# A change to a kernel

A Trainium2 kernel in raw Bass. Each change is traced through the code before it is run; then its result is given, and at the end why.

## The inputs

From the reference program:

~~~python
kernel_name = 'mk_hybrid_d1_jaxref_r4_156df9'
~~~

The reference program's inputs, by name, type and shape:

~~~text
L0_attn_a_x: float32 [2, 2048, 256]
L0_attn_a_Wq: float32 [16, 256, 16]
L0_attn_a_Wk: float32 [16, 256, 16]
L0_attn_a_Wv: float32 [16, 256, 16]
L0_attn_b_in_proj_w: float32 [8, 1024, 256]
L0_attn_b_conv_w: float32 [8, 512, 1, 4]
L0_attn_b_conv_b: float32 [8, 512]
L0_attn_b_out_proj_w: float32 [8, 256, 512]
L0_attn_b_router_w1: float32 [128, 256]
L0_attn_b_router_w2: float32 [8, 128]
L0_ffn_weight: float32 [256, 256]
~~~

## The kernel

This version passes the check below. Parts that the changes do not touch are left out, as marked.

~~~python
from contextlib import ExitStack
import numpy as np
import concourse.bass as bass
from concourse import mybir
F32 = mybir.dt.float32
F32R = mybir.dt.float32r
BF16 = mybir.dt.bfloat16
ALU = mybir.AluOpType
ACT = mybir.ActivationFunctionType
AX = mybir.AxisListType
P = 128
BATCH, SEQ, EMB = 2, 2048, 256
TOK = BATCH * SEQ
TILES = TOK // P
SBLK = TOK // 512
KC = EMB // P
HEADS, DH = 16, 16
GRP = 4
# ... lines 19 to 21 left out
EXPERTS, INNER, TAPS, RH = 8, 512, 4, 128
CCH = INNER // P
EPS = 1e-5
SCORE_SCALE = float(DH) ** -0.5
NEG = -1e30
SPLIT_Q = (0, 0, 0, 1, 1, 2)
SPLIT_K = (0, 1, 2, 0, 1, 0)
QK_ROWS = DH * len(SPLIT_Q)
MAX_ROWS = 3 * GRP
S_ROWS = QK_ROWS + MAX_ROWS
# ... lines 32 to 37 left out
class Chain:
    def __init__(self, eng, sem, base=0):
        self.eng, self.sem, self.base, self.n = eng, sem, base, 0
    def __call__(self, ins):
        ins.then_inc(self.sem, 1)
        self.n += 1
        self.eng.wait_ge(self.sem, self.base + self.n)
# ... lines 45 to 50 left out
class Norm:
    def __init__(self, env, name, sb, ps, used=None, per=1, outputs=None):
        sem = env["sem"]
        self.used, self.per = used, per
        self.env, self.res, self.outputs = env, env["res"], outputs
# ... lines 56 to 58 left out
        self.eps, self.nhalf, self.threehalf, self.power = (sb("n_" + n, [P, 4]) for n in ("eps", "nhalf", "threehalf", "power"))
# ... lines 60 to 63 left out
        self.ps_t = ps("ps_t", [P, KC, 512])
# ... lines 65 to 67 left out
        self.high_done_s, self.low_done_s, self.set_s = sem(name + "_high"), sem(name + "_low"), sem(name + "_set")
# ... lines 69 to 73 left out
        for buf, value in ((self.eps, EPS), (self.nhalf, -0.5), (self.threehalf, 1.5), (self.power, -0.5)):
            pool.memset(buf[:], value).then_inc(self.set_s, 1)
        pool.wait_ge(self.set_s, 4)
    def root_of(self, pool, i, j):
        link = Chain(pool, self.root_chain_s, i * 6)
# ... lines 79 to 86 left out
        pool.tensor_tensor(self.rstd[:, j], y, sq, ALU.mult).then_inc(self.root_done_s, 1)
    def norm(self, dve, i, j):
        link = Chain(dve, self.var_chain_s, i * 6)
        st = self.stats[:, j]
        for t in range(4):
            ins = dve.bn_stats(st[:, t], self.res[:, i * 4 + t, :])
        link(ins)
        even, odd = st[:, :, 1], st[:, :, 4]
        mean, var, tmp = self.mean[:, j], self.var[:, j], self.tmp[:, j]
        link(dve.tensor_tensor(mean, even, odd, ALU.add))
        link(dve.tensor_scalar(mean, mean, 0.5, None, ALU.mult))
        link(dve.tensor_tensor(tmp, even, odd, ALU.subtract))
        link(dve.scalar_tensor_tensor(out=tmp, in0=tmp, scalar=0.25, in1=tmp, op0=ALU.mult, op1=ALU.mult))
        link(dve.tensor_tensor(var, st[:, :, 2], st[:, :, 5], ALU.add))
        dve.scalar_tensor_tensor(out=var, in0=var, scalar=1.0 / EMB, in1=tmp, op0=ALU.mult, op1=ALU.add)\
           .then_inc(self.var_ready_s, 1)
    def apply(self, dve, i, j):
        dve.wait_ge(self.root_done_s, i + 1)
        dve.wait_ge(self.transposed_s, i + 1)
        for t in range(4):
# ... lines 107 to 112 stand in the diff
        for c in range(KC):
            for t in range(4):
                ins = pe.transpose(self.ps_t[:, c, t * P:(t + 1) * P], self.xn[:, j, t, c * P:(c + 1) * P],
                                   self.env["ident"][:])
        ins.then_inc(self.transposed_s, 1)
    def high(self, act, i, j):
# ... lines 119 to 121 left out
        act.activation(self.hi(i, j), self.ps_t[:], ACT.Copy).then_inc(self.high_done_s, 1)
    def low(self, dve, i, j):
        dve.wait_ge(self.high_done_s, i + 1)
        dve.tensor_tensor(self.lo(i, j), self.ps_t[:], self.hi(i, j).bitcast(F32), ALU.subtract)\
# ... lines 126 to 132 stand in the diff
        def ps(name, shape):
            return ctx.enter_context(nc.psum_tensor("pj_" + name, shape, F32))
# ... lines 135 to 172 stand in the diff
                act.wait_ge(loaded_w, 48)
                act.activation(w_hi[:], w_raw[:], ACT.Copy).then_inc(w_hi_done, 1)
                norm.high(act, 0, 0)
                def step(i, p, left):
                    if left > 0:
                        norm.high(act, i + 1, 1 - p)
                    act.wait_ge(stored[p], (i - p) * 32 + 64)
                    for j in range(4):
                        act.wait_ge(projected, i * 6 + j + 1 + 12)
                        act.activation(part[:, p, j, 0], ps_p[:, j], ACT.Copy).then_inc(first_done, 1)
                    for j in range(2):
                        act.wait_ge(projected, i * 6 + j + 5 + 12)
                        act.activation(v_all[:, bass.ds(i * 4 + 2 * j, 2), :, :].rearrange("p a h d -> p (a h d)"),
                                       ps_p[:, 4 + j], ACT.Copy).then_inc(v_done, 1)
                    for j in range(4):
                        act.wait_ge(rest_done, i * 4 + j + 1 + 4)
                        act.activation(part[:, p, j, 1], rest[:, j], ACT.Copy).then_inc(mid_done, 1)
                pipeline(act, step)
            @block.gpsimd
            def _(pool):
                pool.sem_inc(low_done, 4)
                norm.constants(pool)
                for i in range(3):
                    norm.root_of(pool, i, i % 2)
                def step(i, p, left):
                    if left > 2:
                        norm.root_of(pool, i + 3, 1 - p)
                    for j in range(4):
                        pool.wait_ge(mid_done, i * 4 + j + 1)
                        pool.tensor_tensor(part[:, p, j, 2], rest[:, j], part[:, p, j, 1], ALU.subtract)\
                            .then_inc(low_done, 1)
                pipeline(pool, step)
# ... lines 205 to 219 stand in the diff
                    if left > 0:
                        norm.low(dve, i + 1, 1 - p)
                    for j in range(4):
                        dve.wait_ge(first_done, i * 4 + j + 1)
                        dve.wait_ge(low_done, i * 4 + j + 1)
                        dve.tensor_tensor(rest[:, j], ps_p[:, j], part[:, p, j, 0], ALU.subtract).then_inc(rest_done, 1)
# ... lines 226 to 231 stand in the diff
                pe.sem_inc(norm.low_done_s, 1)
                pe.sem_inc(projected, 12)
                pe.wait_ge(loaded_c, env["const_dmas"] * 16)
                norm.turn(pe, 0, 0)
                pe.wait_ge(w_lo_done, 1)
                def step(i, p, left):
# ... lines 238 to 251 left out
                    for j in range(2):
                        pe.wait_ge(v_done, i * 2 + j + 1)
                        for t in range(2):
                            n = 0
                            tok = slice((2 * j + t) * P, (2 * j + t + 1) * P)
                            for c in range(KC):
                                for a, b in ((hi, w_hi), (lo, w_hi), (hi, w_lo)):
                                    ins = pe.matmul(ps_p[:, 4 + j, t * EMB:(t + 1) * EMB], a[:, c, tok], b[:, 2, c],
                                                    start=(n == 0), stop=(n == 3 * KC - 1))
# ... lines 261 to 266 stand in the diff
def max_stream():
    out = []
    for b, q in attention_blocks():
        block = [("max", b, q, qt, pair, ch) for qt in range(4) for pair in range(GRP // 2) for ch in range(q + 1)]
# ... lines 271 to 273 left out
    out, wait = [], 0
    for step, last in steps_of_max:
# ... lines 276 to 297 left out
    order = []
    for x, (b, q, u) in enumerate(tiles):
        mine = ahead[x]
        cut = 1
# ... lines 302 to 312 left out
def phase_attention(nc, env, qk_parts, max_rows):
    with ExitStack() as ctx:
        def sb(name, shape, dt=F32):
            return ctx.enter_context(nc.sbuf_tensor("at_" + name, shape, dt))
# ... lines 317 to 324 stand in the diff
        mx = sb("mx", [P, 4, GRP, QBLK])
        nm = sb("nm", [P, 4, GRP])
        nm_r = sb("nm_r", [P, 4, GRP])
# ... lines 328 to 334 left out
        prologue, order = attention_prologue(), attention_order()
        kinds = [o[0] for o in order]
        n_score, n_value, n_block = kinds.count("score"), kinds.count("value"), BATCH * QBLK
        SLOT_KINDS = ("max", "lift", "turn")
        n_pro = sum(o[0] in SLOT_KINDS for o in prologue)
# ... lines 340 to 346 stand in the diff
        slot_made, slot_read = sem("at_slot_made"), sem("at_slot_read")
        nm_ready, lift_chain = sem("at_nm_ready"), sem("at_lift_chain")
# ... lines 349 to 354 left out
        def item_end(b, g):
            return g * n_value - (BATCH - 1 - b) * (n_value // BATCH)
# ... lines 357 to 378 stand in the diff
                for b in range(BATCH):
                    pool.memset(vb[b][:, :, :, DH:], 1.0).then_inc(v_ones, 1)
                for g in steps(pool, NGRP):
                    for b in range(BATCH):
                        if not first(g):
                            pool.wait_ge(valued, item_end(b, g))
                        for t in range(KTILES):
                            ins = pool.tensor_copy(vb[b][:, t, :, 0:DH], v_all[:, b * KTILES + t, bass.ts(g, GRP), :])
# ... lines 387 to 393 stand in the diff
                        pe.wait_ge(qk_loaded[b], (g + 1 + ahead) * QK_DMAS * 16)
                    diag = ch == q
# ... lines 396 to 413 left out
                for step in prologue:
# ... lines 415 to 417 left out
                        max_step(step, k % 2, 0, 0)
                    elif step[0] == "lift":
# ... lines 420 to 425 stand in the diff
                        kind, b, q = step[:3]
                        if kind in SLOT_KINDS:
# ... lines 428 to 443 left out
                        elif kind == "value":
                            u = step[3]
                            if u == 0 and q == 0:
                                pe.wait_ge(v_copied[b], g + 1)
                                pe.wait_ge(v_ones, BATCH)
# ... lines 449 to 470 left out
            def _(act):
                with act.Fori(0, NGRP) as g:
                    s = n = k = 0
                    turn_slot = 0
                    for step in order:
                        kind, b, q = step[:3]
                        if kind == "score":
# ... lines 478 to 483 left out
                            act.activation(probs[:, unit % 2, h, 0:width], ps_s[:, s % S_BANKS, 0:width], ACT.Exp,
                                           scale=SCORE_SCALE).then_inc(exped, 1)
# ... lines 486 to 496 left out
            def _(dve):
                def max_step(step, slot, made):
                    _, b, q, qt, pair, ch = step
# ... lines 500 to 528 left out
                with dve.Fori(0, NGRP) as g:
                    k = n_lift = n_turn = 0
                    for step in order:
                        kind, b, q = step[:3]
                        made = g * n_slot + n_pro + k
# ... lines 534 to 540 left out
                        elif kind == "turn":
                            dve.wait_ge(slot_made, made + 1)
# ... lines 543 to 549 left out
                            dve.tensor_tensor(r, r, gain[:].rearrange("p t h d -> p t (h d)"), ALU.add)\
                                .then_inc(slot_read, 1)
                            n_turn += 1
# ... lines 553 to 559 stand in the diff
        def ps(n, shape):
# ... lines 561 to 583 stand in the diff
                        sp.wait_ge(added, s + 1 + 1)
                        sp.dma_start(ov[:, bass.ts(s, 4), :], res[:, bass.ts(s, 4), :]).then_inc(stored, 16)
                    sp.wait_ge(stored, SBLK * 16)
            @block.scalar
            def _(act):
# ... lines 589 to 595 stand in the diff
                        norm.high(act, i + 1, 1 - p)
                pipeline(act, step)
            @block.gpsimd
            def _(pool):
                norm.constants(pool)
                for i in range(3):
                    norm.root_of(pool, i, i % 2)
                def step(i, p, left):
                    if left > 2:
                        norm.root_of(pool, i + 3, 1 - p)
                pipeline(pool, step)
# ... lines 607 to 632 stand in the diff
                    if left > 1:
                        norm.apply(dve, i + 2, p)
# ... lines 635 to 638 left out
                    dve.wait_ge(made, i + 1 + 2)
                    r = res[:, bass.ds(i * 4, 4), :]
                    dve.scalar_tensor_tensor(out=r, in0=ps_f[:], scalar=scale[:, 0:1], in1=r,
                                             op0=ALU.mult, op1=ALU.add).then_inc(added, 1)
                pipeline(dve, step)
            @block.tensor
            def _(pe):
# ... lines 646 to 664 stand in the diff
                    norm.wait_parts(pe, i)
                    pe.wait_ge(added, i + 1)
                    for t in range(4):
                        n = 0
                        for c in range(KC):
                            for a in (norm.xt_hi, norm.xt_lo):
                                ins = pe.matmul(ps_f[:, t], a[:, p, c, t * P:(t + 1) * P], w_tern[:, c],
                                                start=(n == 0), stop=(n == 2 * KC - 1))
# ... lines 673 to 679 stand in the diff
        def ps(n, shape):
            return ctx.enter_context(nc.psum_tensor("rt_" + n, shape, F32))
        def sem(n):
            return env["sem"]("rt_" + n)
        ident, res, ht_hi, ht_lo = env["ident"], env["res"], env["ht_hi"], env["ht_lo"]
        norm = Norm(env, "rt_n", sb, ps, outputs=(ht_hi, ht_lo))
        w1_raw = sb("w1_raw", [P, KC, RH])
        w1_hi = sb("w1_hi", [P, KC, RH], F32R)
        w1_lo = sb("w1_lo", [P, KC, RH], F32R)
        w2 = sb("w2", [P, EXPERTS])
        res_cur = sb("res_cur", [P, 2, 4, EMB])
# ... lines 691 to 693 left out
        idx = sb("idx", [P, TILES, EXPERTS])
        cand = sb("cand", [P, TILES, EXPERTS])
# ... lines 696 to 702 stand in the diff
        ps_c = ps("ps_c", [P, 2, P])
        loaded, w1_hi_done, w1_lo_done = sem("loaded"), sem("w1_hi"), sem("w1_lo")
        hidden, silu_done, logit = sem("hidden"), sem("silu"), sem("logit")
# ... lines 706 to 767 stand in the diff
                    if left > 2:
# ... lines 769 to 772 left out
                dve.wait_ge(logit, SBLK + 2)
                dve.wait_ge(idx_done, 1)
# ... lines 775 to 785 left out
                dve.tensor_tensor(cand[:], lg[:], wide(m1), ALU.subtract).then_inc(shifted, 1)
# ... lines 787 to 800 left out
            def _(pe):
# ... lines 802 to 807 left out
                def step(i, p, left):
# ... lines 809 to 820 left out
                    pe.wait_ge(moved, i + 1)
# ... lines 822 to 825 left out
                    ins.then_inc(turned, 1)
# ... lines 827 to 837 left out
def phase_mixture(nc, env, win_t, conv_w, conv_b, wout_t, comb_t, keep_hist):
    with ExitStack() as ctx:
        def sb(n, shape, dt=F32):
            return ctx.enter_context(nc.sbuf_tensor("mx_" + n, shape, dt))
        def ps(n, shape):
            return ctx.enter_context(nc.psum_tensor("mx_" + n, shape, F32))
# ... lines 844 to 856 stand in the diff
        comb = sb("comb", [P, 2, 512])
# ... lines 858 to 863 left out
        part = sb("part", [P, KC, 512])
        ps_x, ps_z = ps("ps_x", [P, 2, 512]), ps("ps_z", [P, 2, 512])
        ps_o = ps("ps_o", [P, 2, KC, 512])
        def w_in(buf, par, c, col):
            at = c * 2 * INNER + col
            return buf[:, par, at:at + P]
# ... lines 870 to 877 stand in the diff
        hist_done, weighted, added = sem("hist"), sem("weighted"), sem("added")
        CH_E = SBLK * CCH
# ... lines 880 to 887 left out
        with nc.Block() as block:
            @block.sync
            def _(sp):
# ... lines 891 to 911 stand in the diff
            @block.tensor
            def _(pe):
                pe.sem_inc(o_made, ACT_BUFS)
                def gated_in(par, e, s, j, n, c):
                    k = n * CCH + c
                    if s is not None and c == 0:
                        pe.wait_ge(w_lo_done, (e + 1) * CCH)
                    tok = bass.ds(s * 512, 512)
                    for out, made, freed, col in ((ps_x, x_made, x_copied, INNER), (ps_z, z_made, gated, 0)):
# ... lines 921 to 927 left out
                        ins.then_inc(made, 1)
# ... lines 929 to 949 left out
            @block.scalar
            def _(act):
# ... lines 952 to 959 stand in the diff
                    act.wait_ge(lo_done, k + 1)
                    act.activation(act_x[:, c % 2], conv[:, c % 2], ACT.Silu).then_inc(silu_done, 1)
                def cut(n, c):
# ... lines 963 to 965 left out
                    act.activation(act_hi[:, c], act_x[:, c % 2], ACT.Copy).then_inc(hi_done, 1)
                with act.Fori(0, EXPERTS // 2) as pair:
                    for par, e, s, j, n, prev in walk(act, pair):
                        for c in range(CCH):
# ... lines 970 to 972 left out
                            act.activation(xin[:, c, HIST:], ps_x[:, c % 2], ACT.Copy).then_inc(x_copied, 1)
# ... lines 974 to 980 left out
                            if isinstance(s, int) and s == 1:
                                if c == 0:
                                    act.wait_ge(w_loaded, (e + 2) * 32)
# ... lines 984 to 990 left out
                    last = (pair + 1) * 2 * SBLK - 1
# ... lines 992 to 995 left out
            def _(dve):
# ... lines 997 to 1029 left out
                with dve.Fori(0, EXPERTS // 2) as pair:
                    for par, e, s, j, n, prev in walk(dve, pair):
                        for c in range(CCH):
# ... lines 1033 to 1037 left out
                            if c == CCH - 1 and prev is not None:
                                dve.wait_ge(comb_loaded[1 - j], (n + j) * 8)
                                weigh(1 - j, n - 1)
                    last = (pair + 1) * 2 * SBLK - 1
                    multiply(last, CCH - 1)
                    dve.wait_ge(comb_loaded[1], (last + 1) * 8)
                    weigh(1, last)
            @block.gpsimd
            def _(pool):
                pool.sem_inc(lo_done, 2)
                pool.sem_inc(added, 1)
                def cut_weights(e, par, piece):
                    at = slice(piece * PIECE, (piece + 1) * PIECE)
                    pool.wait_ge(w_hi_done, e * CCH + piece + 1)
                    pool.tensor_tensor(w_lo[:, par, at], w_raw[:, at], w_hi[:, par, at].bitcast(F32), ALU.subtract)\
                        .then_inc(w_lo_done, 1)
                def low(n, c):
                    k = n * CCH + c
                    pool.wait_ge(hi_done, k + 1)
                    pool.tensor_tensor(act_lo[:, c], act_x[:, c % 2], act_hi[:, c].bitcast(F32), ALU.subtract)\
                        .then_inc(lo_done, 1)
                def accumulate(s, n):
# ... lines 1060 to 1067 stand in the diff
                            if isinstance(s, int) and s == 1:
                                cut_weights(e + 1, 1 - par, c)
# ... lines 1070 to 1078 left out
                    last = (pair + 1) * 2 * SBLK - 1
# ... lines 1080 to 1082 left out
def transformer(nc, x, wq_t, wk_t, wv_t, win_t, conv_w, conv_b, wout_t, w1_t, w2_t, wf_t,
                identity, identity_b, mask_q, mask_k, max_rows, ones, keep_hist, out):
    qk_parts = nc.dram_tensor("qk_parts", [2, 3, EMB, TOK], BF16, kind="Internal").ap()
    comb_t = nc.dram_tensor("comb_t", [TILES, EXPERTS, P], F32, kind="Internal").ap()
    with ExitStack() as ctx:
        def keep(name, shape, dt=F32):
            return ctx.enter_context(nc.sbuf_tensor("sb_" + name, shape, dt))
        env = {"sem": lambda name: ctx.enter_context(nc.semaphore(name))}
        consts = {"ident": (identity, F32, P), "ones": (ones, F32, P), "identb": (identity_b, BF16, P),
                  "mask_q": (mask_q, BF16, P), "mask_k": (mask_k, BF16, P)}
        for name, (_, dt, n) in consts.items():
# ... lines 1094 to 1116 stand in the diff
    import concourse.bacc as bacc
    from concourse.bass_utils import run_bass_kernel_spmd
# ... lines 1119 to 1146 left out
~~~

## The check

Each version is built for the chip and then run in the instruction-level simulator with its race detector on. The run must end, and the outputs must be finite and agree with the reference within bounds. A version can fail by a data race, a semaphore race, a deadlock, NaN or inf, wrong values, a read of memory that it has not written, or a refusal by the build. The simulator fills memory that was never written with NaN and refuses most reads of bytes that still belong to an earlier tile. The race detector takes semaphore waits and drains, with what follows from them, as order. Queue order serves between TensorE's matmuls and transposes, except in the row-tile case below; on another engine it does not order a compute instruction's write after an earlier compute instruction's read, whatever the distance. It also counts as data races, when nothing orders them, two engines on one PSUM bank and 32-partition quadrant, reads included; two matmuls from different row tiles of one tiling mode into one bank and quadrant; and two Pool instructions in which different Q7 cores both read or both write the same 16 partitions, the cores being counted from each operand's start partition. A wait on an engine's compute instruction covers its earlier compute instructions. Most reads of SBUF or PSUM bytes last written under another tensor's name are refused, padding included.

## Change 1, to the kernel above

~~~diff
--- before.py
+++ after.py
@@ -107,6 +107,15 @@
             ins = dve.tensor_scalar(self.xn[:, j, t], self.res[:, i * 4 + t, :], self.mean[:, j, t:t + 1],
                                     self.rstd[:, j, t:t + 1], ALU.subtract, ALU.mult)
         ins.then_inc(self.normed_s, 1)
+    def begin(self, dve, ready):
+        for i in range(2):
+            ready(i)
+            self.norm(dve, i, i)
+        self.apply(dve, 0, 0)
+        ready(2)
+        self.norm(dve, 2, 0)
+        self.apply(dve, 1, 1)
+        self.low(dve, 0, 0)
     def turn(self, pe, i, j):
         pe.wait_ge(self.normed_s, i + 1)
         pe.wait_ge(self.low_done_s, i + 1)
@@ -126,7 +135,13 @@
            .then_inc(self.low_done_s, 1)
     def wait_parts(self, pe, i):
         pe.wait_ge(self.low_done_s, i + 1 + 1)
-def phase_project(nc, env, x, wq_t, wk_t, wv_t, qk_parts):
+def load_qk(sp, env, qk_parts, b, g):
+    for t, (buf, split) in enumerate(((env["q"][b], SPLIT_Q), (env["k"][b], SPLIT_K))):
+        for r, p in enumerate(split):
+            src = qk_parts[t, p, bass.ts(g, GRP * DH), b * SEQ:(b + 1) * SEQ]
+            sp.dma_start(buf[DH * r:DH * (r + 1)], src.rearrange("(j d) t -> d j t", d=DH))\
+              .then_inc(env["qk_loaded"][b], 16)
+def phase_project(nc, env, consts, x, wq_t, wk_t, wv_t, wf_t, qk_parts):
     with ExitStack() as ctx:
         def sb(name, shape, dt=F32):
             return ctx.enter_context(nc.sbuf_tensor("pj_" + name, shape, dt))
@@ -135,38 +150,50 @@
         def sem(name):
             return env["sem"]("pj_" + name)
         res, v_all = env["res"], env["v_all"]
+        part = sb("part", [P, 2, 4, 3, 512], BF16)
         w_raw = sb("w_raw", [P, 3, KC, EMB])
         w_hi = sb("w_hi", [P, 3, KC, EMB], F32R)
         w_lo = sb("w_lo", [P, 3, KC, EMB], F32R)
-        part = sb("part", [P, 2, 4, 3, 512], BF16)
         rest = sb("rest", [P, 4, 512])
         ps_p = ps("ps_p", [P, 6, 512])
+        f_raw, below = sb("f_raw", [P, KC, EMB]), sb("below", [P, KC, EMB])
+        absum, abcopy, half, nhalf = (sb(n, [P, 1]) for n in ("absum", "abcopy", "half", "neg_half"))
+        w_tern, scale = env["w_tern"], env["scale"]
         loaded_x = [sem("loaded_x0"), sem("loaded_x1"), sem("loaded_x_rest")]
         loaded_w, loaded_c = sem("loaded_w"), env["const_loaded"]
         w_hi_done, w_lo_done = sem("w_hi"), sem("w_lo")
         projected, first_done, rest_done, mid_done, low_done = (
             sem("projected"), sem("first"), sem("rest"), sem("mid"), sem("low"))
         norm = Norm(env, "pj_n", sb, ps, projected, 6)
-        v_done, stored = sem("v_done"), [sem("stored0"), sem("stored1")]
+        v_done, stored = sem("v_done"), env["stored"]
+        f_loaded, f_summed, f_total, f_chain = sem("f_loaded"), sem("f_summed"), sem("f_total"), sem("f_chain")
         with nc.Block() as block:
             @block.sync
             def _(sp):
                 for j in range(2):
                     sp.sem_inc(stored[j], 64)
                 xv = x.rearrange("b (n p) d -> p (b n) d", p=P)
-                for s in range(SBLK):
+                def load_x(s):
                     sp.dma_start(res[:, 4 * s:4 * s + 4, :], xv[:, 4 * s:4 * s + 4, :]).then_inc(loaded_x[min(s, 2)], 16)
-                    if s < 3:
-                        w = (wq_t, wk_t, wv_t)[s]
-                        sp.dma_start(w_raw[:, s], w.rearrange("(c p) n -> p c n", p=P)).then_inc(loaded_w, 16)
+                load_x(0)
+                for s, w in enumerate((wq_t, wk_t, wv_t)):
+                    sp.dma_start(w_raw[:, s], w.rearrange("(c p) n -> p c n", p=P)).then_inc(loaded_w, 16)
+                load_x(1)
+                for name, (src, _, _) in consts.items():
+                    sp.dma_start(env[name][:], src).then_inc(env["const_loaded"], 16)
+                for s in range(2, SBLK):
+                    load_x(s)
+                sp.dma_start(f_raw[:], wf_t.rearrange("(c p) n -> p c n", p=P)).then_inc(f_loaded, 16)
                 def step(i, p, left):
                     for j in range(4):
                         dst = qk_parts[j // 2, :, (j % 2) * P:(j % 2 + 1) * P, bass.ds(i * 512, 512)]
                         sp.wait_ge(low_done, i * 4 + j + 1 + 4)
                         sp.dma_start(dst.rearrange("a p t -> p a t"), part[:, p, j]).then_inc(stored[p], 16)
+                    if left == SBLK // 2 - 2:
+                        for j in range(2):
+                            sp.wait_ge(stored[j], (i + 1) * 32 + 64)
+                        load_qk(sp, env, qk_parts, 0, 0)
                 pipeline(sp, step)
-                for j in range(2):
-                    sp.wait_ge(stored[j], (SBLK // 2 + 1) * 64)
             @block.scalar
             def _(act):
                 act.sem_inc(v_done, 2)
@@ -205,15 +232,12 @@
             @block.vector
             def _(dve):
                 dve.sem_inc(rest_done, 4)
-                for i in range(2):
-                    dve.wait_ge(loaded_x[i], 16)
-                    norm.norm(dve, i, i)
-                    norm.apply(dve, i, i)
-                dve.wait_ge(loaded_x[2], 16 * (SBLK - 2))
-                norm.norm(dve, 2, 0)
-                dve.wait_ge(w_hi_done, 1)
-                dve.tensor_tensor(w_lo[:], w_raw[:], w_hi[:].bitcast(F32), ALU.subtract).then_inc(w_lo_done, 1)
-                norm.low(dve, 0, 0)
+                def ready(i):
+                    dve.wait_ge(loaded_x[i], 16 if i < 2 else 16 * (SBLK - 2))
+                    if i == 2:
+                        dve.wait_ge(w_hi_done, 1)
+                        dve.tensor_tensor(w_lo[:], w_raw[:], w_hi[:].bitcast(F32), ALU.subtract).then_inc(w_lo_done, 1)
+                norm.begin(dve, ready)
                 def step(i, p, left):
                     if left > 1:
                         norm.apply(dve, i + 2, p)
@@ -226,6 +250,17 @@
                         if j == 1 and left > 2:
                             norm.norm(dve, i + 3, 1 - p)
                 pipeline(dve, step)
+                link = Chain(dve, f_chain)
+                dve.wait_ge(f_loaded, 16)
+                link(dve.tensor_reduce(absum[:], f_raw[:], AX.XY, ALU.add, apply_absolute_value=True))
+                dve.tensor_copy(abcopy[:], absum[:]).then_inc(f_summed, 1)
+                dve.wait_ge(f_total, 1)
+                link(dve.tensor_scalar(scale[:], norm.ps_t[:, 0, 0:1], 1.0 / (EMB * EMB), EPS, ALU.mult, ALU.max))
+                link(dve.tensor_scalar(half[:], scale[:], 0.5, None, ALU.mult))
+                link(dve.tensor_scalar(nhalf[:], scale[:], -0.5, None, ALU.mult))
+                link(dve.tensor_scalar(below[:], f_raw[:], nhalf[:, 0:1], None, ALU.is_lt))
+                dve.scalar_tensor_tensor(out=w_tern[:], in0=f_raw[:], scalar=half[:, 0:1], in1=below[:],
+                                         op0=ALU.is_gt, op1=ALU.subtract)
             @block.tensor
             def _(pe):
                 pe.sem_inc(norm.transposed_s, 2)
@@ -261,6 +296,9 @@
                                     n += 1
                         ins.then_inc(projected, 1)
                 pipeline(pe, step)
+                pe.wait_ge(norm.low_done_s, SBLK + 1)
+                pe.wait_ge(f_summed, 1)
+                pe.matmul(norm.ps_t[:, 0, 0:1], env["ones"][:], abcopy[:], start=True, stop=True).then_inc(f_total, 1)
 LEAD = 18
 def attention_blocks():
     return [(b, q) for b in range(BATCH) for q in range(QBLK)]
@@ -317,8 +355,9 @@
         sem = env["sem"]
         ident, identb, mask_q, mask_k = env["ident"], env["identb"], env["mask_q"], env["mask_k"]
         res, v_all = env["res"], env["v_all"]
-        kb = [sb(f"k{b}", [S_ROWS, GRP, SEQ], BF16) for b in range(BATCH)]
-        qb = [sb(f"q{b}", [S_ROWS, GRP, SEQ], BF16) for b in range(BATCH)]
+        env["k"].append(sb("k1", [S_ROWS, GRP, SEQ], BF16))
+        env["q"].append(sb("q1", [S_ROWS, GRP, SEQ], BF16))
+        kb, qb = env["k"], env["q"]
         vb = [sb(f"v{b}", [P, KTILES, GRP, 32]) for b in range(BATCH)]
         probs = sb("probs", [P, 2, GRP, 512])
         o_t = sb("o_t", [P, 512])
@@ -340,7 +379,7 @@
         pro_lifts = sum(o[0] == "lift" for o in prologue)
         n_slot = sum(k in SLOT_KINDS for k in kinds)
         assert n_pro % 2 == 0 and n_slot % 2 == 0 and n_score % GRP == 0 and n_value % 2 == 0
-        qk_loaded = [sem(f"at_qk_loaded{b}") for b in range(BATCH)]
+        qk_loaded = env["qk_loaded"]
         v_copied = [sem(f"at_v_copied{b}") for b in range(BATCH)]
         rows_set, v_ones = sem("at_rows_set"), sem("at_v_ones")
         scored, exped, valued = sem("at_scored"), sem("at_exped"), sem("at_valued")
@@ -357,22 +396,17 @@
         with nc.Block() as block:
             @block.sync
             def _(sp):
+                for j in range(2):
+                    sp.wait_ge(env["stored"][j], (SBLK // 2 + 1) * 64)
+                load_qk(sp, env, qk_parts, 1, 0)
                 for b in range(BATCH):
                     sp.dma_start(kb[b][QK_ROWS:S_ROWS], max_rows).then_inc(rows_set, 16)
-                def load(b, g):
-                    for t, (buf, split) in enumerate(((qb[b], SPLIT_Q), (kb[b], SPLIT_K))):
-                        for r, p in enumerate(split):
-                            src = qk_parts[t, p, bass.ts(g, GRP * DH), b * SEQ:(b + 1) * SEQ]
-                            sp.dma_start(buf[DH * r:DH * (r + 1)], src.rearrange("(j d) t -> d j t", d=DH))\
-                              .then_inc(qk_loaded[b], 16)
-                load(0, 0)
-                load(1, 0)
                 with sp.Fori(1, NGRP) as g:
                     for b in range(BATCH):
                         sp.wait_ge(valued, item_end(b, g))
-                        load(b, g)
+                        load_qk(sp, env, qk_parts, b, g)
                 sp.wait_ge(valued, item_end(0, NGRP))
-                load(0, 0)
+                load_qk(sp, env, qk_parts, 0, 0)
                 sp.wait_ge(qk_loaded[0], (NGRP + 1) * QK_DMAS * 16)
             @block.gpsimd
             def _(pool):
@@ -387,7 +421,6 @@
                         ins.then_inc(v_copied[b], 1)
             @block.tensor
             def _(pe):
-                pe.wait_ge(rows_set, BATCH * 16)
                 def max_step(step, slot, g, ahead):
                     _, b, q, qt, pair, ch = step
                     if (qt, pair, ch) == (0, 0, 0) and q == 0:
@@ -420,6 +453,7 @@
                         lift(k % 2, n_lift)
                         n_lift += 1
                     k += step[0] in SLOT_KINDS
+                pe.wait_ge(rows_set, BATCH * 16)
                 with pe.Fori(0, NGRP) as g:
                     s = k = v = n_lift = n_turn = 0
                     for step in order:
@@ -553,7 +587,7 @@
                         k += kind in SLOT_KINDS
 def transposed_block(res, s):
     return res[:, bass.ts(s, 4), :].rearrange("p t d -> p (t d)").rearrange("p (c q) -> p c q", c=KC)
-def phase_ffn(nc, env, name, w_t, untranspose, out=None):
+def phase_ffn(nc, env, name, untranspose, out=None):
     with ExitStack() as ctx:
         def sb(n, shape, dt=F32):
             return ctx.enter_context(nc.sbuf_tensor(f"{name}_{n}", shape, dt))
@@ -561,23 +595,15 @@
             return ctx.enter_context(nc.psum_tensor(f"{name}_{n}", shape, F32))
         def sem(n):
             return env["sem"](f"{name}_{n}")
-        ident, ones, res = env["ident"], env["ones"], env["res"]
-        w_raw = sb("w_raw", [P, KC, EMB])
-        w_tern = sb("w_tern", [P, KC, EMB], F32R)
-        below = sb("below", [P, KC, EMB])
-        absum = sb("absum", [P, 1])
-        scale, half, nhalf = sb("scale", [P, 1]), sb("half", [P, 1]), sb("nhalf", [P, 1])
+        ident, res, w_tern, scale = env["ident"], env["res"], env["w_tern"], env["scale"]
         ps_f = ps("ps_f", [P, 4, EMB])
-        ps_w = ps("ps_w", [P, 512])
-        ps_a = ps("ps_a", [P, 4, EMB])
-        loaded, summed, total, tern = sem("loaded"), sem("summed"), sem("total"), sem("tern")
-        made, added, chain = sem("made"), sem("added"), sem("chain")
+        ps_a = ps("ps_a", [P, 2, 4, EMB])
+        made, added = sem("made"), sem("added")
         turned, joined, stored = sem("turned"), sem("joined"), sem("stored")
         norm = Norm(env, name + "_n", sb, ps, made)
         with nc.Block() as block:
             @block.sync
             def _(sp):
-                sp.dma_start(w_raw[:], w_t.rearrange("(c p) n -> p c n", p=P)).then_inc(loaded, 16)
                 if out is not None:
                     ov = out.rearrange("b (n p) d -> p (b n) d", p=P)
                     with sp.Fori(0, SBLK) as s:
@@ -589,7 +615,7 @@
                 if untranspose:
                     for s in range(SBLK):
                         act.wait_ge(turned, s + 1)
-                        act.activation(res[:, 4 * s:4 * s + 4, :], ps_a[:], ACT.Copy).then_inc(joined, 1)
+                        act.activation(res[:, 4 * s:4 * s + 4, :], ps_a[:, s % 2], ACT.Copy).then_inc(joined, 1)
                 norm.high(act, 0, 0)
                 def step(i, p, left):
                     if left > 0:
@@ -607,26 +633,10 @@
             @block.vector
             def _(dve):
                 dve.sem_inc(added, 1)
-                link = Chain(dve, chain)
-                dve.wait_ge(loaded, 16)
-                link(dve.tensor_reduce(absum[:], w_raw[:], AX.XY, ALU.add, apply_absolute_value=True))
-                dve.tensor_copy(half[:], absum[:]).then_inc(summed, 1)
-                for i in range(2):
+                def ready(i):
                     if untranspose:
                         dve.wait_ge(joined, i + 1)
-                    norm.norm(dve, i, i)
-                    norm.apply(dve, i, i)
-                if untranspose:
-                    dve.wait_ge(joined, 3)
-                norm.norm(dve, 2, 0)
-                dve.wait_ge(total, 1)
-                link(dve.tensor_scalar(scale[:], ps_w[:, 0:1], 1.0 / (EMB * EMB), EPS, ALU.mult, ALU.max))
-                link(dve.tensor_scalar(half[:], scale[:], 0.5, None, ALU.mult))
-                link(dve.tensor_scalar(nhalf[:], scale[:], -0.5, None, ALU.mult))
-                link(dve.tensor_scalar(below[:], w_raw[:], nhalf[:, 0:1], None, ALU.is_lt))
-                dve.scalar_tensor_tensor(out=w_tern[:], in0=w_raw[:], scalar=half[:, 0:1], in1=below[:],
-                                         op0=ALU.is_gt, op1=ALU.subtract).then_inc(tern, 1)
-                norm.low(dve, 0, 0)
+                norm.begin(dve, ready)
                 if untranspose:
                     dve.wait_ge(joined, SBLK)
                 def step(i, p, left):
@@ -646,19 +656,16 @@
                 pe.sem_inc(norm.transposed_s, 2)
                 pe.sem_inc(norm.low_done_s, 1)
                 pe.sem_inc(made, 2)
-                pe.wait_ge(summed, 1)
-                pe.matmul(ps_w[:, 0:1], ones[:], half[:], start=True, stop=True).then_inc(total, 1)
                 if untranspose:
                     for s in range(SBLK):
-                        if s:
-                            pe.wait_ge(joined, s)
+                        if s > 1:
+                            pe.wait_ge(joined, s - 1)
                         for t in range(4):
                             for c in range(KC):
-                                ins = pe.transpose(ps_a[:, t, c * P:(c + 1) * P],
+                                ins = pe.transpose(ps_a[:, s % 2, t, c * P:(c + 1) * P],
                                                    transposed_block(res, s)[:, c, t * P:(t + 1) * P], ident[:])
                         ins.then_inc(turned, 1)
                 norm.turn(pe, 0, 0)
-                pe.wait_ge(tern, 1)
                 def step(i, p, left):
                     if left > 0:
                         norm.turn(pe, i + 1, 1 - p)
@@ -673,7 +680,14 @@
                                 n += 1
                     ins.then_inc(made, 1)
                 pipeline(pe, step)
-def phase_router(nc, env, w1_t, w2_t, comb_t):
+WIN, WOUT = KC * 2 * INNER, CCH * EMB
+def load_weights(sp, env, win_t, wout_t, e):
+    w_raw = env["w_raw"]
+    sp.dma_start(w_raw[:, 0:WIN].rearrange("p (c n) -> p c n", c=KC),
+                 win_t[bass.ds(e, 1)].rearrange("a (c p) n -> p (a c) n", p=P)).then_inc(env["w_loaded"], 16)
+    sp.dma_start(w_raw[:, WIN:].rearrange("p (c n) -> p c n", c=CCH),
+                 wout_t[bass.ds(e, 1)].rearrange("a (c p) n -> p (a c) n", p=P)).then_inc(env["w_loaded"], 16)
+def phase_router(nc, env, w1_t, w2_t, win_t, wout_t):
     with ExitStack() as ctx:
         def sb(n, shape, dt=F32):
             return ctx.enter_context(nc.sbuf_tensor("rt_" + n, shape, dt))
@@ -696,7 +710,7 @@
         pick1 = sb("pick1", [P, TILES, EXPERTS])
         pick2 = sb("pick2", [P, TILES, EXPERTS])
         m1, m2 = sb("m1", [P, TILES]), sb("m2", [P, TILES])
-        comb_tt = sb("comb_tt", [P, 2, P])
+        comb_tt = env["comb_tt"]
         ps_r = ps("ps_r", [P, 512])
         ps_l = ps("ps_l", [P, TILES, EXPERTS])
         ps_b = ps("ps_b", [P, KC, 512])
@@ -706,62 +720,64 @@
         shifted, exp_done, comb_done, comb_turned, comb_copied = (
             sem("shifted"), sem("exp"), sem("comb"), sem("comb_turned"), sem("comb_copied"))
         moved, turned, kept = sem("moved"), sem("turned"), sem("kept")
-        chain, stored, idx_done = sem("chain"), sem("stored"), sem("idx")
+        chain, idx_done = sem("chain"), sem("idx")
         with nc.Block() as block:
             @block.sync
             def _(sp):
                 sp.dma_start(w1_raw[:], w1_t.rearrange("(c p) n -> p c n", p=P)).then_inc(loaded, 16)
                 sp.dma_start(w2[:], w2_t).then_inc(loaded, 16)
-                sp.wait_ge(comb_copied, 1)
-                for half in range(2):
-                    dst = comb_t[half * 16:(half + 1) * 16].rearrange("a e t -> (a e) t")
-                    sp.dma_start(dst, comb_tt[:, half]).then_inc(stored, 16)
-                sp.wait_ge(stored, 32)
+                load_weights(sp, env, win_t, wout_t, 0)
             @block.gpsimd
             def _(pool):
                 pool.iota(idx[:], pattern=[[0, TILES], [1, EXPERTS]], base=0, channel_multiplier=0,
                           allow_small_or_imprecise_dtypes=True).then_inc(idx_done, 1)
                 norm.constants(pool)
-                def move(i, p):
-                    pool.wait_ge(turned, i + 1)
-                    pool.tensor_copy(res_cur[:, p], res[:, bass.ds(i * 4, 4), :]).then_inc(moved, 1)
-                move(0, 0)
                 for i in range(3):
                     norm.root_of(pool, i, i % 2)
                 def step(i, p, left):
                     if left > 2:
                         norm.root_of(pool, i + 3, 1 - p)
-                    if left > 0:
-                        move(i + 1, 1 - p)
                 pipeline(pool, step)
+                pool.wait_ge(env["w_hi_done"], CCH)
+                pool.tensor_tensor(env["w_lo"][:, 0], env["w_raw"][:], env["w_hi"][:, 0].bitcast(F32), ALU.subtract)\
+                    .then_inc(env["w_lo_done"], CCH)
             @block.scalar
             def _(act):
                 act.sem_inc(silu_done, 1)
                 act.sem_inc(kept, 1)
                 act.wait_ge(loaded, 32)
                 act.activation(w1_hi[:], w1_raw[:], ACT.Copy).then_inc(w1_hi_done, 1)
+                def move(i, p):
+                    src = res[:].rearrange("p t d -> p (t d)")[:, bass.ds(i * (4 * EMB), 4 * EMB)]
+                    act.activation(res_cur[:, p].rearrange("p t d -> p (t d)"), src, ACT.Copy).then_inc(moved, 1)
+                act.wait_ge(turned, 2)
+                move(0, 0)
                 norm.high(act, 0, 0)
                 def step(i, p, left):
                     if left > 0:
                         norm.high(act, i + 1, 1 - p)
                     act.wait_ge(hidden, i + 1)
                     act.wait_ge(logit, i + 1)
+                    act.wait_ge(turned, i + 2)
                     act.activation(rh[:, p], ps_r[:], ACT.Silu).then_inc(silu_done, 1)
+                    if left > 0:
+                        move(i + 1, 1 - p)
                     act.wait_ge(turned, i + 1 + 2)
                     act.activation(transposed_block(res, i), ps_b[:], ACT.Copy).then_inc(kept, 1)
                 pipeline(act, step)
+                act.wait_ge(env["w_loaded"], 32)
+                act.activation(env["w_hi"][:, 0], env["w_raw"][:], ACT.Copy).then_inc(env["w_hi_done"], CCH)
                 act.wait_ge(shifted, 1)
                 act.activation(ex[:], cand[:], ACT.Exp).then_inc(exp_done, 1)
             @block.vector
             def _(dve):
                 link = Chain(dve, chain)
-                for i in range(2):
-                    norm.norm(dve, i, i)
-                    norm.apply(dve, i, i)
-                norm.norm(dve, 2, 0)
-                dve.wait_ge(w1_hi_done, 1)
-                dve.tensor_tensor(w1_lo[:], w1_raw[:], w1_hi[:].bitcast(F32), ALU.subtract).then_inc(w1_lo_done, 1)
-                norm.low(dve, 0, 0)
+                def ready(i):
+                    if i == 2:
+                        dve.wait_ge(w1_hi_done, 1)
+                        dve.tensor_tensor(w1_lo[:], w1_raw[:], w1_hi[:].bitcast(F32), ALU.subtract)\
+                            .then_inc(w1_lo_done, 1)
+                norm.begin(dve, ready)
                 def step(i, p, left):
                     if left > 1:
                         norm.apply(dve, i + 2, p)
@@ -844,13 +860,10 @@
         def sem(n):
             return env["sem"]("mx_" + n)
         res, ht_hi, ht_lo = env["res"], env["ht_hi"], env["ht_lo"]
-        WIN, WOUT = KC * 2 * INNER, CCH * EMB
         PIECE = (WIN + WOUT) // CCH
         HIST = TAPS - 1
         ACT_BUFS = 4
-        w_raw = sb("w_raw", [P, WIN + WOUT])
-        w_hi = sb("w_hi", [P, 2, WIN + WOUT], F32R)
-        w_lo = sb("w_lo", [P, 2, WIN + WOUT], F32R)
+        w_raw, w_hi, w_lo = env["w_raw"], env["w_hi"], env["w_lo"]
         cw = sb("cw", [P, EXPERTS, CCH, TAPS])
         cb = sb("cb", [P, EXPERTS, CCH])
         keep = sb("keep", [P, SBLK])
@@ -870,8 +883,9 @@
         def w_out(buf, par, ch, half):
             at = WIN + ch * EMB + half * P
             return buf[:, par, at:at + P]
-        w_loaded, c_loaded, comb_loaded = sem("w_loaded"), sem("c_loaded"), [sem("comb_loaded0"), sem("comb_loaded1")]
-        w_hi_done, w_lo_done, hist_zero = sem("w_hi"), sem("w_lo"), sem("hist_zero")
+        w_loaded, w_hi_done, w_lo_done = env["w_loaded"], env["w_hi_done"], env["w_lo_done"]
+        c_loaded, comb_stored, comb_loaded = sem("c_loaded"), sem("comb_stored"), [sem("comb_loaded0"), sem("comb_loaded1")]
+        hist_zero = sem("hist_zero")
         x_made, z_made, o_made = sem("x_made"), sem("z_made"), sem("o_made")
         x_copied, gated, silu_done, hi_done = sem("x_copied"), sem("gated"), sem("silu"), sem("hi")
         tap, mul_done, lo_done = sem("tap"), sem("mul"), sem("lo")
@@ -891,21 +905,19 @@
                 sp.dma_start(cw[:], conv_w).then_inc(c_loaded, 16)
                 sp.dma_start(cb[:], conv_b).then_inc(c_loaded, 16)
                 sp.dma_start(keep[:], keep_hist).then_inc(c_loaded, 16)
-                def load_weights(e):
-                    sp.dma_start(w_raw[:, 0:WIN].rearrange("p (c n) -> p c n", c=KC),
-                                 win_t[bass.ds(e, 1)].rearrange("a (c p) n -> p (a c) n", p=P)).then_inc(w_loaded, 16)
-                    sp.dma_start(w_raw[:, WIN:].rearrange("p (c n) -> p c n", c=CCH),
-                                 wout_t[bass.ds(e, 1)].rearrange("a (c p) n -> p (a c) n", p=P)).then_inc(w_loaded, 16)
+                for half in range(2):
+                    dst = comb_t[half * 16:(half + 1) * 16].rearrange("a e t -> (a e) t")
+                    sp.dma_start(dst, env["comb_tt"][:, half]).then_inc(comb_stored, 16)
+                sp.wait_ge(comb_stored, 32)
                 def turn(pair, last):
                     for par, e, s, j, n, prev in walk(sp, pair):
                         if isinstance(s, int) and s == 0:
                             sp.wait_ge(w_lo_done, (e + 1) * CCH)
-                            load_weights(EXPERTS - 1 if last and par else e + 1)
+                            load_weights(sp, env, win_t, wout_t, EXPERTS - 1 if last and par else e + 1)
                         sp.wait_ge(weighted, n + 1)
                         src = comb_t[bass.ds(s * 4, 4), bass.ds(e, 1), :].rearrange("a e t -> e a t")
                         sp.dma_start(comb[:, j].rearrange("p (a t) -> p a t", a=4), src.to_broadcast([P, 4, P]))\
                           .then_inc(comb_loaded[j], 16)
-                load_weights(0)
                 with sp.Fori(0, EXPERTS // 2 - 1) as pair:
                     turn(pair, False)
                 turn(EXPERTS // 2 - 1, True)
@@ -952,8 +964,6 @@
                 act.sem_inc(x_copied, 2)
                 act.sem_inc(gated, 2)
                 act.sem_inc(silu_done, 2)
-                act.wait_ge(w_loaded, 32)
-                act.activation(w_hi[:, 0], w_raw[:], ACT.Copy).then_inc(w_hi_done, CCH)
                 def silu(n, c):
                     k = n * CCH + c
                     act.wait_ge(tap, (k + 1) * TAPS)
@@ -1060,8 +1070,6 @@
                     pool.wait_ge(weighted, n + 1 + 2)
                     r = res[:, bass.ds(s * 4, 4), :].rearrange("p t d -> p (t d)")
                     pool.tensor_tensor(r, r, part[:].rearrange("p c q -> p (c q)"), ALU.add).then_inc(added, 1)
-                for piece in range(CCH):
-                    cut_weights(0, 0, piece)
                 with pool.Fori(0, EXPERTS // 2) as pair:
                     for par, e, s, j, n, prev in walk(pool, pair):
                         for c in range(CCH):
@@ -1094,23 +1102,28 @@
             env[name] = keep(name, [P, n], dt)
         env["res"] = keep("res", [P, TILES, EMB])
         env["const_loaded"], env["const_dmas"] = env["sem"]("const_loaded"), len(consts)
-        with nc.Block() as block:
-            @block.sync
-            def _(sp):
-                for name, (src, _, _) in consts.items():
-                    sp.dma_start(env[name][:], src).then_inc(env["const_loaded"], 16)
-                sp.wait_ge(env["const_loaded"], len(consts) * 16)
+        env["w_tern"], env["scale"] = keep("w_tern", [P, KC, EMB], F32R), keep("scale", [P, 1])
         with ExitStack() as attention:
             env["v_all"] = attention.enter_context(nc.sbuf_tensor("v_all", [P, TILES, HEADS, DH], F32))
-            phase_project(nc, env, x, wq_t, wk_t, wv_t, qk_parts)
+            for name in ("k", "q"):
+                env[name] = [attention.enter_context(nc.sbuf_tensor(f"at_{name}0", [S_ROWS, GRP, SEQ], BF16))]
+            env["qk_loaded"] = [env["sem"](f"qk_loaded{b}") for b in range(BATCH)]
+            env["stored"] = [env["sem"](f"qk_stored{j}") for j in range(2)]
+            phase_project(nc, env, consts, x, wq_t, wk_t, wv_t, wf_t, qk_parts)
             phase_attention(nc, env, qk_parts, max_rows)
-        phase_ffn(nc, env, "f1", wf_t, False)
+        phase_ffn(nc, env, "f1", False)
         with ExitStack() as mixture:
-            env["ht_hi"] = mixture.enter_context(nc.sbuf_tensor("ht_hi", [P, KC, TOK], F32R))
-            env["ht_lo"] = mixture.enter_context(nc.sbuf_tensor("ht_lo", [P, KC, TOK], F32R))
-            phase_router(nc, env, w1_t, w2_t, comb_t)
+            def for_mixture(name, shape, dt=F32):
+                return mixture.enter_context(nc.sbuf_tensor(name, shape, dt))
+            env["ht_hi"], env["ht_lo"] = (for_mixture(n, [P, KC, TOK], F32R) for n in ("ht_hi", "ht_lo"))
+            env["w_raw"] = for_mixture("w_raw", [P, WIN + WOUT])
+            env["w_hi"], env["w_lo"] = (for_mixture(n, [P, 2, WIN + WOUT], F32R) for n in ("w_hi", "w_lo"))
+            env["comb_tt"] = for_mixture("comb_tt", [P, 2, P])
+            for name in ("w_loaded", "w_hi_done", "w_lo_done"):
+                env[name] = env["sem"](name)
+            phase_router(nc, env, w1_t, w2_t, win_t, wout_t)
             phase_mixture(nc, env, win_t, conv_w, conv_b, wout_t, comb_t, keep_hist)
-        phase_ffn(nc, env, "f2", wf_t, True, out)
+        phase_ffn(nc, env, "f2", True, out)
 def kernel(L0_attn_a_x, L0_attn_a_Wq, L0_attn_a_Wk, L0_attn_a_Wv, L0_attn_b_in_proj_w, L0_attn_b_conv_w,
            L0_attn_b_conv_b, L0_attn_b_out_proj_w, L0_attn_b_router_w1, L0_attn_b_router_w2, L0_ffn_weight):
     import ml_dtypes
~~~

### Trace

1. The diff in order.
- Norm.begin: one order for the first norm/apply/low calls.
- load_qk becomes global; phase_project takes consts and wf_t.
- Project: part allocated first; new f_raw, below, absum, abcopy, half, neg_half; semaphores f_*; stored taken from env.
- Project sync: consts and f_raw loaded here, early load_qk(0, 0), final stored wait gone. DVE and PE tails build w_tern and scale through ps_t.
- Attention: k1/q1 local, k0/q0 shared; stored waits at the start; rows_set wait after the prologue.
- FFN: weight work removed, ps_a doubled.
- Router: expert-0 weight load and cuts moved in, moves go from Pool to ACT, comb store moved out.
- Mixture: shared weights, comb store at the start. Transformer: const block removed, new tensors.

2. Does begin break same-engine WAR? `apply(0, 0)` reads mean[:,0] and rstd[:,0]; `norm(2, 0)` then rewrites stats, mean, tmp and var at index 0. Queue order does not cover this on DVE. In norm, four bn_stats are followed by `link(ins)`, whose wait covers earlier DVE instructions, apply(0, 0) included, before mean is written. The bn_stats target stats[:,0] was last read by the sixth link of norm(0, 0), already waited. var[:,0] is read by Pool root 0, and apply(0, 0) waited `root_done_s` >= 1. Pool's rstd[:,0] for root 2 follows var_ready, which follows those links. No open pair remains.

3. Counts in begin: norm calls stay in order 0, 1, 2 with bases 0, 6, 12 and six links each. apply(1, 1) waits transposed_s >= 2, given by `pe.sem_inc(norm.transposed_s, 2)`. low(0, 0) needs high 0, which needs turn 0, which needs apply 0, already issued. The ready(2) waits on w_hi_done and w1_hi_done depend only on loads and an ACT copy made before norm.high. No cycle forms. Later, norm(3, 1) rewrites mean[:,1] behind its own bn_stats link, after apply(1, 1).

4. Early load_qk: SBLK = 8, so left == 2. `if left > 0: norm.high(act, i + 1...)` and `left > 2` with i + 3 fit left = 7 - i in the last trips, hence i = 5. The wait is 6*32 + 64 = 256. stored[0] holds 64 + 3 blocks (0, 2, 4) * 4 * 16 = 256; stored[1] with 1, 3, 5 also 256. These are all the increments issued so far, so only full completion meets the wait. load_qk(0) reads tokens 0..2047, blocks 0 to 3, already landed; stores of blocks 6 and 7 touch other tokens. The pipeline helper is left out, but i = 5 must differ from left > 2 trips.

5. Stores of part may be in flight when project ends. Could attention overwrite those bytes? part is 2*4*3*512*2 = 24 KiB, first after v_all, k0, q0. Attention's first local tensors are k1 and q1, 16 KiB each, so they occupy that place with stack allocation. The sync queue waits stored >= (4+1)*64 = 320 = 64 + 4*64 before load_qk(1, 0) and the row DMAs. Lifted rows for b = 1 come after its max steps, which wait qk_loaded[1]. The overlay is covered.

6. Is rows_set late? It guards kb rows 96 to 107. The prologue has no score steps; scores start in the Fori, after the wait. Lines 396 to 413 are left out, but a max step cannot use the lifted q rows that it helps to produce, so its contraction stops before row 96. At the end, load_qk(0, 0) plus the wait at (NGRP+1) is as before.

7. Ternary weights: consts are in before `pe.wait_ge(loaded_c, ...)`, the only printed constant gate in project, and the block end orders other engines later. f_raw is waited by f_loaded 16. absum is linked before abcopy; f_summed precedes the matmul. ps_t[:,0] was last read by low 7: the initial 1 plus eight lows makes low_done_s 9 = SBLK + 1. DVE reads ps_t after f_total. scale, half, nhalf, below are each linked before use. One PSUM input per DVE instruction. w_tern's last write has no increment, yet its reader sits in a later Block, like mixture's last `added` update of res read by f2 with no wait.

8. Project space: constants 1.75, res 32, w_tern 2, v_all 32, k0/q0 32, part 24, w 18, rest 8, f 4, Norm about 24: about 178 KiB of about 208. PSUM stays at 6 + 2 banks.

9. FFN PSUM: ps_f 2, ps_a 4, ps_t 2, total 8 banks of 8. Untranspose: s = 0, 1 write halves 0 and 1; s = 2 waits joined >= 1, meaning block 0 was read; s = 7 waits joined >= 6, meaning block 5. ACT reads a half distinct from the one PE fills. ready waits joined 1, 2, 3, and SBLK before the steps.

10. Router move: ACT's final wait in a step is turned >= i + 3 after block i, so turned starts at 2. move(0) waits 2. In step i, move(i+1) waits i + 2, meaning block i-1, the previous user of res_cur[1-p], was transposed. The write of transposed_block(res, i) follows turned i + 3, and PE had waited moved i + 1, so ACT's own read of block i is ordered. For deadlock: moved(i+1) is issued before ACT waits on the transpose of block i, and moved(i) was issued a step earlier. Block 7 makes no move. The left-out PE lines cannot need a later move than the printed `moved, i + 1`.

11. Expert 0: w_loaded 32, w_hi_done 4, Pool w_lo_done 4, the old totals. Mixture loads expert 1 after w_lo_done 4, and later cut_weights waits 5 onward. All operands are SBUF. All three tensors keep one name across phases, and f1 leaves no DMA that could touch their bytes.

12. comb_tt is written in router and stored in mixture; comb_stored 32 is waited before any comb load. Router space is near 161 KiB shared plus some 35. Mixture grows by about 3 KiB (w_tern, comb_tt); its full total cannot be formed because lines 858 to 863 are left out, so a small doubt stays.

13. Nothing certain was found. The riskiest access is the attention write over part's bytes, closed by `sp.wait_ge(env["stored"][j], (SBLK // 2 + 1) * 64)`; next is norm(2, 0) after apply(0, 0), closed by `link(ins)`. The forecast is a pass, with residual risk in mixture space and hidden lines.

Verdict before the run: it passes the check (chance of passing: 80 in 100).

### Result

The version passed the check.

## Why change 1 passed

A near version failed with a data race:

~~~text
RaceCondition: Single-core race (core 0)
WRITE(at_k1) without proper synchronization with prior op READ(pj_part) that updates qk_stored0 to 272, but this WRITE only waited on qk_stored0 >= 256. Both are SDMA packets (numbered per (queue, engine) ring, over the whole run, in the order their producers registered them): prior is packets on HWDGE queue of SP (qSPDynamicHW) engines 0,1,2,3,4,5,6,7,8,9,10,11,12,13,14,15 (#53 on engine 0); current is packets on HWDGE queue of SP (qSPDynamicHW) engines 0,1,2,3,4,5,6,7,8,9,10,11 (#62 on engine 0): the two DMAs spray these bytes over their engines differently (or the simulator does not know wh [cut]
[cut]
~~~

From that version to this one:

~~~diff
--- before.py
+++ after.py
@@ -397,9 +397,9 @@
             @block.sync
             def _(sp):
-                for b in range(BATCH):
-                    sp.dma_start(kb[b][QK_ROWS:S_ROWS], max_rows).then_inc(rows_set, 16)
                 for j in range(2):
                     sp.wait_ge(env["stored"][j], (SBLK // 2 + 1) * 64)
                 load_qk(sp, env, qk_parts, 1, 0)
+                for b in range(BATCH):
+                    sp.dma_start(kb[b][QK_ROWS:S_ROWS], max_rows).then_inc(rows_set, 16)
                 with sp.Fori(1, NGRP) as g:
                     for b in range(BATCH):
@@ -422,5 +422,4 @@
             @block.tensor
             def _(pe):
-                pe.wait_ge(rows_set, BATCH * 16)
                 def max_step(step, slot, g, ahead):
                     _, b, q, qt, pair, ch = step
@@ -455,4 +454,5 @@
                         n_lift += 1
                     k += step[0] in SLOT_KINDS
+                pe.wait_ge(rows_set, BATCH * 16)
                 with pe.Fori(0, NGRP) as g:
                     s = k = v = n_lift = n_turn = 0
~~~

The tightest place is the start of attention. Project no longer waits for its last stores, so DMAs reading `part` can still be in flight when `at_k1` is allocated over those bytes. `part` takes 24,576 bytes per partition and k1 takes 16,384.

Each `stored` semaphore starts at 64 and gains 64 per block. After blocks 0, 2 and 4 `stored[0]` is 256, and block 6 brings it to 320. In attention `sp.wait_ge(env["stored"][j], (SBLK // 2 + 1) * 64)` waits for 320, the full count, before `load_qk(sp, env, qk_parts, 1, 0)` and before the `max_rows` DMAs.

The near version issued the `max_rows` DMAs above that wait. Its message fits: the read of `pj_part` that brings `qk_stored0` to 272 is block 6's first store. The write had waited only for 256, the value from project's `left == SBLK // 2 - 2` wait. The 12-engine spray fits the 12 rows from `QK_ROWS` to `S_ROWS`, and in the near version `load_qk(sp, env, qk_parts, 1, 0)` already stood behind the wait for 320, so the writer is the `kb[1]` row DMA.

The deciding rule: two DMAs on one queue that spray the shared bytes over their engines differently are unordered, and by the DMA page only the full semaphore count shows completion. The message applies it. Before the change, project ended by waiting for both `stored` semaphores.

The trace in hindsight. The forecast was right. Step 5 decided it: it found the overlay, recounted as 64 + 4*64 = 320, and put both `load_qk(1, 0)` and the row DMAs behind the wait. 

Step 6 rested on left-out lines 396 to 413 for the rows a max step reads, step 4 on the hidden `pipeline` helper, step 8 on an estimated Norm size, step 10 on the inferred start of `turned` at 2 and hidden PE lines, and step 12 on unlisted router and mixture buffers. The pass settles for the build and the simulator that space suffices and that no race or deadlock shows there. Chip behaviour was not run.

To carry over. When a phase's final wait on DMA stores moves into the next phase, check that every write there to the reused bytes, small DMAs on the same queue included, comes after the wait for the full semaphore count.
